# A change to a kernel

A Trainium2 kernel in raw Bass. Each change is traced through the code before it is run; then its result is given, and at the end why.

## The inputs

From the reference program:

~~~python
kernel_name = 'mk_macaron_d2_jaxref_r4_281ae0'
~~~

The reference program's inputs, by name, type and shape:

~~~text
L0_attn_x: float32 [16, 512, 256]
L0_attn_Wqkv: float32 [3, 768, 256]
L0_attn_bqkv: float32 [3, 768]
L0_attn_Wout: float32 [3, 256, 256]
L0_attn_bout: float32 [3, 256]
L0_ffn_W_up: float32 [1024, 256]
L0_ffn_W_down: float32 [256, 1024]
L0_ffn_W_q: float32 [512, 256]
L0_ffn_keys: float32 [4, 64, 2, 64]
L0_ffn_down_embed: float32 [1024, 256]
L0_ffn_up_embed: float32 [1024, 256]
L1_attn_Wq: float32 [256, 256]
L1_attn_Wk: float32 [256, 256]
L1_attn_Wv: float32 [256, 256]
L1_ffn_W_r: float32 [256, 256]
L1_ffn_W_k: float32 [256, 256]
L1_ffn_W_v: float32 [256, 256]
L1_ffn_mu_r: float32 [256]
L1_ffn_mu_k: float32 [256]
~~~

## The kernel

This version passes the check below. Parts that the changes do not touch are left out, as marked.

~~~python
import itertools
from contextlib import ExitStack
import numpy as np
import concourse.bass as bass
from concourse import mybir
from concourse.alu_op_type import AluOpType as ALU
ACT = mybir.ActivationFunctionType
AX = mybir.AxisListType
F32 = mybir.dt.float32
F32R = mybir.dt.float32r
P = 128
B, S, D = 16, 512, 256
N = B * S
DC = D // P
EPS = 1e-5
class Turn:
    def __init__(self, group, step, unroll):
        self.group, self.step, self.unroll = group + step // unroll if step // unroll else group, step % unroll, unroll
# ... lines 19 to 22 left out
    def exists(self, first=0, last=None):
        if not isinstance(self.group, int):
            return True
        n = self.group * self.unroll + self.step
        return n >= first and (last is None or n < last)
    def times(self, per, plus):
        return self.group * (self.unroll * per) + (self.step * per + plus)
    def rows(self, size, offset=0, count=None):
        return bass.ds(self.times(size, offset), size if count is None else count)
class Track:
    def __init__(self, sem, *marks, inc=1):
        self.sem, self.marks, self.inc = sem, marks, inc
    def mark(self, instruction, name=None):
        assert name is None or name in self.marks
        instruction.then_inc(self.sem, self.inc)
    def wait(self, engine, turn, name=None, alone=False):
        at = self.marks.index(name) + 1 if name else len(self.marks)
        n = len(self.marks) * self.inc
        engine.wait_ge(self.sem, turn.times(n, at * self.inc))
        if alone:
            engine.nop(nofuse=True)
# ... lines 44 to 106 left out
class Norm:
    def __init__(self, m, tiles, x_of, half):
        self.tiles, self.x_of, self.half = tiles, x_of, half
        self.bs, self.mv = m.sbuf("bs", 2, tiles, 6), m.sbuf("mv", 2, tiles, 2)
        self.ve, self.rstd = m.sbuf("ve", 2, tiles), m.sbuf("rstd", 2, tiles)
        self.d_ln = m.track("d_ln", "bn", "mv")
        self.g_ln = m.track("g_ln", "ve", "rstd")
        self.d_h = m.track("d_h")
    def statistics(self, dve, t):
        k, x = t.step % 2, self.x_of(t)
        for v in range(self.tiles):
            last = dve.bn_stats(self.bs[:, k, v, :], x[:, v, :])
        self.d_ln.mark(last, "bn")
        self.d_ln.wait(dve, t, "bn", alone=True)
        for v in range(self.tiles):
            last = dve.bn_aggr(self.mv[:, k, v, :], self.bs[:, k, v, :])
        self.d_ln.mark(last, "mv")
    def root(self, pool, t):
        k = t.step % 2
        self.d_ln.wait(pool, t, "mv", alone=True)
        self.g_ln.mark(pool.tensor_scalar(self.ve[:, k, :], self.mv[:, k, :, 1], EPS, None, ALU.add), "ve")
# ... lines 128 to 130 left out
    def scale(self, dve, t, h):
        k, x = t.step % 2, self.x_of(t)
        self.g_ln.wait(dve, t, "rstd")
        for v in range(self.tiles):
            last = dve.tensor_scalar(h[:, v, :], x[:, v, :], self.mv[:, k, v, 0:1],
# ... lines 136 to 140 left out
def row_tiles(a, t):
    return a[t.rows(S), :].rearrange("(v p) d -> p v d", p=P)
# ... lines 143 to 146 left out
V = 2
EC = EXPERTS // P
HALF = EC // 2
def expert_ffn(nc, name, src, dst, w):
    with ExitStack() as ctx:
# ... lines 152 to 222 left out
        norm = Norm(m, V, lambda t: xt[t.step % 4], half)
        shift, a_h = m.sbuf("shift", 2, 2, V), m.track("a_h")
        g_shift = m.track("g_shift", "product", "shift")
        t_hT, a_hT, d_hT = m.track("t_hT"), m.track("a_hT"), m.track("d_hT")
# ... lines 227 to 247 left out
        rows = lambda a, t: a[t.rows(V * P), :].rearrange("(v p) d -> p v d", p=P)
        first, end = Turn(0, 0, unroll), Turn(count // unroll - 1, unroll - 1, unroll)
        with nc.Block() as block:
            @block.sync
            def _(sp):
                def load(t):
                    k = t.step % 4
                    sp.dma_start(xt[k][:], rows(src, t)).then_inc(s_ld[k].sem, 16)
                def store(t):
                    k = t.step % 2
                    d_out.wait(sp, t, "1")
                    sp.dma_start(rows(dst, t), yt[k][:]).then_inc(s_st[k].sem, 16)
# ... lines 260 to 271 left out
            def _(pool):
# ... lines 273 to 301 left out
                def root(t):
                    k = t.step % 2
                    norm.root(pool, t)
                    norm.g_ln.wait(pool, t, "rstd")
                    g_shift.mark(pool.tensor_tensor(shift[:, k, 0, :], norm.mv[:, k, :, 0], norm.rstd[:, k, :], ALU.mult), "product")
                    g_shift.wait(pool, t, "product", alone=True)
# ... lines 308 to 340 left out
            def _(pe):
# ... lines 342 to 350 left out
                def similar(t, v):
                    if v == 0:
                        a_hT.wait(pe, t)
                        d_hT.wait(pe, t)
# ... lines 355 to 452 left out
            def _(act):
                def normed(t):
# ... lines 455 to 459 left out
                    for v in range(V):
                        last = act.activation(h[:, v, :], xt[t.step % 4][:, v, :], ACT.Identity,
                                              bias=shift[:, k, 1, v:v + 1], scale=norm.rstd[:, k, v:v + 1])
# ... lines 463 to 550 left out
            def _(dve):
                def front(t):
                    slot_wait(dve, s_ld, t)
                    norm.statistics(dve, t)
                def turned(t):
                    a_hT.wait(dve, t)
                    x = hT[t.step % 4]
                    d_hT.mark(dve.tensor_tensor(x[1][:].rearrange("p c n -> p (c n)"), p_sim[:],
                                                x[0][:].rearrange("p c n -> p (c n)").bitcast(F32),
                                                ALU.subtract))
                def maxes(t, v, picks):
                    if picks[0] == 0:
                        a_sim.wait(dve, t, str(v), alone=True)
# ... lines 564 to 573 left out
                def best(t, v):
                    g_cand.wait(dve, t, str(v), alone=True)
                    if (t - 1).exists():
                        a_te.wait(dve, t - 1, str(v), alone=True)
# ... lines 578 to 670 left out
def channel_mix(nc, name, src, dst, w):
    with ExitStack() as ctx:
        m = Memory(nc, ctx, name)
        T = S // P
# ... lines 675 to 689 left out
        norm = Norm(m, T, lambda t: xt[t.step % 4], half)
# ... lines 691 to 697 left out
        with nc.Block() as block:
# ... lines 699 to 724 left out
            def _(pool):
                pool.wait_ge(s_z, 2)
                norm.root(pool, Turn(0, 0, unroll))
                norm.root(pool, Turn(0, 1, unroll))
                def step(t):
                    if (t + 2).exists(last=count):
                        norm.root(pool, t + 2)
                turns(pool, count, unroll, step)
            @block.tensor
            def _(pe):
                pe.wait_ge(s_id, 16)
                def turn_h(t):
                    norm.d_h.wait(pe, t)
# ... lines 738 to 774 left out
                        turn_h(t + 1)
                    keys(t)
                    receptance(t)
                    values(t)
                turns(pe, count, unroll, step)
            @block.scalar
            def _(act):
                act.wait_ge(s_z, 1)
                def turned(t):
                    t_hT.wait(act, t)
                    if (t - 1).exists():
                        d_mix.wait(act, t - 1, "xr")
                    a_hT.mark(act.copy(hT[:, :, 1:], p_tr[:]))
                turned(Turn(0, 0, unroll))
                def step(t):
                    if (t + 1).exists(last=count):
                        turned(t + 1)
                    t_k.wait(act, t)
                    if (t - 1).exists():
                        t_v.wait(act, t - 1)
                    a_k.mark(act.activation(ks[:], p_k[:], ACT.Relu), "relu")
                    a_k.wait(act, t, "relu")
                    a_k.mark(act.activation(ks[:], ks[:], ACT.Square), "square")
                    t_r.wait(act, t)
                    if (t - 1).exists():
                        d_out.wait(act, t - 1, "rk")
                    a_r.mark(act.activation(rs[:], p_r[:], ACT.Sigmoid))
                turns(act, count, unroll, step)
            @block.vector
            def _(dve):
                dve.memset(hT[:, :, 0:1], 0.0).then_inc(s_z, 1)
                dve.memset(half[:], -0.5).then_inc(s_z, 1)
                def mix(t):
                    a_hT.wait(dve, t)
                    d_mix.mark(dve.tensor_tensor(diff[:], hT[:, :, 1:], hT[:, :, 0:S], ALU.subtract), "diff")
                    d_mix.wait(dve, t, "diff")
                    for n, out, free, mark in ((1, xk, t_k, "xk"), (0, xr, t_r, "xr")):
                        if (t - 2).exists():
                            free.wait(dve, t - 2)
                        for c in range(DC):
                            last = dve.scalar_tensor_tensor(out=out[t.step % 2][:, c, :], in0=diff[:, c, :], scalar=mu[:, n, c:c + 1],
                                                            in1=hT[:, c, 0:S], op0=ALU.mult, op1=ALU.add)
                        d_mix.mark(last, mark)
                def output(t):
                    t_v.wait(dve, t)
                    a_r.wait(dve, t)
                    if (t - 1).exists():
                        d_out.wait(dve, t - 1, "y")
                    d_out.mark(dve.tensor_tensor(rk[:], p_v[:], rs[:], ALU.mult), "rk")
                    d_out.wait(dve, t, "rk")
                    if (t - 2).exists():
                        slot_wait(dve, s_st, t - 2)
                    d_out.mark(dve.scalar_tensor_tensor(
                        out=yt[t.step % 2][:], in0=rk[:], scalar=0.5, in1=xt[t.step % 4][:],
                        op0=ALU.mult, op1=ALU.add), "y")
                def front(t):
                    slot_wait(dve, s_ld, t)
                    norm.statistics(dve, t)
                    if (t - 1).exists():
                        t_hT.wait(dve, t - 1)
                    norm.scale(dve, t, h)
                front(Turn(0, 0, unroll))
                dve.wait_ge(s_w, 16 * 5)
                mix(Turn(0, 0, unroll))
                front(Turn(0, 1, unroll))
                def step(t):
                    if (t + 1).exists(last=count):
                        mix(t + 1)
                    if (t + 2).exists(last=count):
                        front(t + 2)
                    output(t)
                turns(dve, count, unroll, step)
MH, HD = 16, D // 16
SLOT = 32
BR = 2
SEGS = S // P
BRANCH_WEIGHT = float(np.float32(1) / np.float32(3))
def dilated_attention(nc, name, src, dst, w):
    with ExitStack() as ctx:
        m = Memory(nc, ctx, name)
# ... lines 855 to 860 stand in the diff
        par, qs = m.sbuf("par", 2), m.sbuf("qs", 2)
        bqs = m.sbuf("bqs", 2, BR, DC)
        spread = m.sbuf("spread", DC, P)
        bvr = m.sbuf("bvr", BR, DC, P)
        bo, bos = m.sbuf("bo", BR, D), m.sbuf("bos", 3, D)
        ident, half = m.sbuf("ident", P), m.sbuf("half", 1)
        with ExitStack() as sub:
            load_split(nc, Memory(nc, sub, name + "w"),
                       [(w[n][br, c * P:(c + 1) * P, :], t[br][0][:, c, :], t[br][1][:, c, :], None)
                        for n, t in (("aq", wq), ("ak", wk), ("av", wv))
                        for br in range(BR) for c in range(DC)])
        xt = [m.sbuf(f"xt{k}", SEGS, D) for k in range(2)]
        xb = [m.sbuf(f"xb{k}", SEGS, D) for k in range(2)]
        yt = [m.sbuf(f"yt{k}", SEGS, D) for k in range(2)]
        h = m.sbuf("h", SEGS, D)
        hT = [[m.sbuf(f"hT{r}{k}", DC, S, dt=F32R) for k in "hl"] for r in range(2)]
        qz = [m.sbuf(f"qz{br}", DC, 2, S) for br in range(BR)]
        kT = [m.sbuf(f"kT{br}", DC, S) for br in range(BR)]
        va = [m.sbuf(f"va{br}", SEGS, MH // 2, 4, HD) for br in range(BR)]
        mneg = m.sbuf("mneg", QUAD, QUAD)
        z = [m.sbuf(f"z{k}", QUAD, QUAD) for k in range(2)]
        rz = m.sbuf("rz", SLOT)
        rzT = m.sbuf("rzT", P)
        ex = [m.sbuf(f"ex{k}", QUAD, QUAD, P) for k in range(2)]
        exT = [m.sbuf(f"exT{k}", QUAD, QUAD, P) for k in range(2)]
        rep = m.sbuf("rep", DC, P)
        oT = [[m.sbuf(f"oT{r}{br}", DC, S) for br in range(BR)] for r in range(2)]
        p_s = [m.psum(f"p_s{i}", QUAD, P) for i in range(QUAD)]
        p_t, p_pr = m.psum("p_t", QUAD, P), m.psum("p_pr", 512)
        p_e = [*p_s[0:QUAD - 1], p_t]
        p_vr, p_ox = m.psum("p_vr", 2, D), m.psum("p_ox", 2, D)
        p_v, p_rep = p_vr[:, 0, :], p_vr[:, 1, :].rearrange("p (c n) -> p c n", c=DC)
        p_o = p_ox[:, 0, :].rearrange("p (c n) -> p c n", c=DC)
        p_y, p_h = p_ox[:, 1, 0:P], p_ox[:, 1, P:2 * P]
        s_w, s_id, s_c, s_b = m.sem("s_w"), m.sem("s_id"), m.sem("s_c"), m.sem("s_b")
        rows, units = B, B * UR
        WEIGHT_DMAS = 7
        SETUP = 4
        quads = [str(b) for b in range(QUAD)]
        s_ld = [m.track(f"s_ld{k}", inc=16) for k in range(2)]
        s_st = [m.track(f"s_st{k}", inc=16) for k in range(2)]
        norm = Norm(m, SEGS, lambda r: xt[r.step % 2], half)
        g_xb = m.track("g_xb")
        parts = [str(b) for b in range(UR)]
        t_hT, d_hi, d_hT = (m.track(k, *parts) for k in ("t_hT", "d_hi", "d_hT"))
        t_qk, a_qk, t_v, a_v = (m.track(k) for k in ("t_qk", "a_qk", "t_v", "a_v"))
        t_s, d_max, a_ex, t_ex, d_ex = (m.track(k, *quads) for k in ("t_s", "d_max", "a_ex", "t_ex", "d_ex"))
        d_rz, t_rz, d_rzT = m.track("d_rz"), m.track("t_rz"), m.track("d_rzT")
        t_av, t_rep, a_rep, d_o = (m.track(k) for k in ("t_av", "t_rep", "a_rep", "d_o"))
        t_y, d_y = m.track("t_y", *parts), m.track("d_y", *parts)
        row_of = lambda t: Turn(t.group, t.step // UR, ROWS)
        ur_of = lambda t: t.step % UR
        first_unit, first_row = Turn(0, 0, ROWS * UR), Turn(0, 0, ROWS)
        last_unit = Turn(units // (ROWS * UR) - 1, ROWS * UR - 1, ROWS * UR)
        last_row = Turn(rows // ROWS - 1, ROWS - 1, ROWS)
        def evicted(e, t):
            u, r = ur_of(t), row_of(t)
            next_row, part = part_of(t)
            if next_row.exists(last=rows):
                d_hT.wait(e, next_row, str(part))
            if (r - 1).exists():
# ... lines 922 to 928 stand in the diff
            return a if br == 0 else a.rearrange("p (two k) -> p two k", two=2)
        def segment(a, br, j):
            if br == 0:
                return a[:, j * P:(j + 1) * P]
            return a.rearrange("p (k two) -> p two k", two=2)[:, j // 2, (j % 2) * P:(j % 2 + 1) * P]
        with nc.Block() as block:
            @block.sync
            def _(sp):
                def load(r):
                    sp.dma_start(xt[r.step % 2][:], row_tiles(src, r)).then_inc(s_ld[r.step % 2].sem, 16)
                load(first_row)
                sp.dma_start(ident[:], w["ident"]).then_inc(s_id, 16)
                for t, k in ((bq, "abq"), (bk, "abk"), (bv, "abv"), (par, "parity")):
                    sp.dma_start(t[:], w[k]).then_inc(s_w, 16)
                sp.dma_start(spread[0:SLOT], w["spread"]).then_inc(s_w, 16)
                sp.dma_start(bo[:].rearrange("p r d -> p (r d)"),
                             w["abo"].rearrange("(o r) d -> o (r d)", o=1).to_broadcast([P, BR * D])).then_inc(s_w, 16)
                sp.dma_start(wo[:], w["ao"].rearrange("r (c p) d -> p r c d", p=P)).then_inc(s_w, 16)
                load(first_row + 1)
                def store(r):
                    d_y.wait(sp, r)
                    sp.dma_start(row_tiles(dst, r), yt[r.step % 2][:]).then_inc(s_st[r.step % 2].sem, 16)
                def step(r):
                    if (r + 2).exists(last=rows):
                        norm.d_h.wait(sp, r)
                        g_xb.wait(sp, r)
                        load(r + 2)
                    if (r - 1).exists():
                        store(r - 1)
                turns(sp, rows, ROWS, step)
                store(last_row)
                for k in range(2):
                    sp.wait_ge(s_st[k].sem, 16 * (rows // 2))
            @block.gpsimd
            def _(pool):
                pool.wait_ge(s_c, 1)
                def biased(r):
                    slot_wait(pool, s_ld, r)
                    if (r - 2).exists():
                        d_y.wait(pool, r - 2)
                    for v in range(SEGS):
                        last = pool.tensor_tensor(xb[r.step % 2][:, v, :], xt[r.step % 2][:, v, :], bos[:, 2, :], ALU.add)
                    g_xb.mark(last)
                def scale(r):
                    k = r.step % 2
                    norm.g_ln.wait(pool, r, "rstd", alone=True)
                    if (r - 1).exists():
                        t_hT.wait(pool, r - 1, "7", alone=True)
                    for v in range(SEGS):
                        last = pool.tensor_scalar(h[:, v, :], xt[k][:, v, :], norm.mv[:, k, v, 0:1],
                                                  norm.rstd[:, k, v:v + 1], ALU.subtract, ALU.mult)
                    norm.d_h.mark(last)
                for r in (first_row, first_row + 1):
                    norm.root(pool, r)
                    scale(r)
                pool.wait_ge(s_b, 4)
                biased(first_row)
                def step(t):
# ... lines 987 to 993 stand in the diff
                turns(pool, units, ROWS * UR, step)
            @block.tensor
            def _(pe):
                pe.wait_ge(s_id, 16)
                def turn_h(r, b):
                    norm.d_h.wait(pe, r)
                    v, c = b // DC, b % DC
                    t_hT.mark(pe.transpose(p_h, h[:, v, c * P:(c + 1) * P], ident[:]), str(b))
                def project(t, c):
                    br, j, r = ur_of(t) // SEGS, t.step % SEGS, row_of(t)
                    if c == 0:
                        if br == 0 and j == 0:
                            d_hT.wait(pe, r, "7")
                        if (t - 1).exists():
                            a_qk.wait(pe, t - 1)
                    x, wt, i = hT[r.step % 2], (wq, wk)[j // DC][br], j % DC
                    last = matmul_split(pe, p_pr[:], [a[:, c, i * P:(i + 1) * P] for a in wt],
                                        [a[:, c, :] for a in x], c == 0, c == DC - 1)
                    if c == DC - 1:
                        t_qk.mark(last)
                def value(t):
                    br, j, r = ur_of(t) // SEGS, t.step % SEGS, row_of(t)
                    x = hT[r.step % 2]
                    if (t - 1).exists():
                        a_v.wait(pe, t - 1)
                    for c in range(DC):
                        last = matmul_split(pe, p_v, [segment(a[:, c, :], br, j) for a in x],
                                            [a[:, c, :] for a in wv[br]], c == 0, c == DC - 1)
                    t_v.mark(last)
                def scores(t):
                    br, j = ur_of(t) // SEGS, t.step % SEGS
                    if j == 0:
                        a_qk.wait(pe, t + (SEGS - 1))
                    if (t - 1).exists():
                        a_ex.wait(pe, t - 1, "3")
                        d_ex.wait(pe, t - 1, "2")
                    for c in range(DC):
                        for e in range(2):
                            for i in range(QUAD):
                                lanes = slice(i * SLOT, (i + 1) * SLOT)
                                mm = pe.matmul(p_s[i][:, 2 * c + e, :], qz[br][lanes, c, e, j * P:(j + 1) * P],
                                               kT[br][lanes, c, j * P:(j + 1) * P], start=True, stop=True)
                                if (c, e) == (DC - 1, 1):
                                    t_s.mark(mm, str(i))
                def turn_ex(t, i):
                    a_ex.wait(pe, t, str(i))
                    if i == QUAD - 1 and (t - 1).exists():
                        d_rzT.wait(pe, t - 1)
                    for n in range(QUAD):
                        last = pe.transpose(p_e[i][:, n, :], ex[t.step % 2][:, i, n, :], ident[:])
                    t_ex.mark(last, str(i))
                def turn_rz(t):
                    d_rz.wait(pe, t)
                    d_ex.wait(pe, t, "3")
                    t_rz.mark(pe.transpose(p_t[0:SLOT, 0, :], rz[:], ident[:]))
                def attend(t):
                    br, j = ur_of(t) // SEGS, t.step % SEGS
                    d_ex.wait(pe, t, "3")
                    a_v.wait(pe, t)
                    if (t - 1).exists():
                        d_o.wait(pe, t - 1)
                    evicted(pe, t)
                    for c in range(DC):
                        for odd in range(2):
                            for b in range(QUAD):
                                lhs = va[br][:, j, QUAD * c + b, 2 * odd:2 * odd + 2, :].rearrange("p a d -> p (a d)")
                                last = pe.matmul(p_o[SLOT * b:SLOT * (b + 1), c, :], lhs, exT[t.step % 2][:, b, 2 * c + odd, :],
                                                 start=odd == 0, stop=odd == 1)
                    t_av.mark(last)
                def repeat(t):
                    d_rzT.wait(pe, t)
                    if (t - 1).exists():
                        a_rep.wait(pe, t - 1)
                    if (t + 1 + SEGS).exists(last=units):
                        a_v.wait(pe, t + 1 + SEGS)
                    for c in range(DC):
                        last = pe.matmul(p_rep[:, c, :], spread[0:SLOT, c, :], rzT[0:SLOT, :], start=True, stop=True)
                    t_rep.mark(last)
                def put_out(r, b):
                    v, k = b // 2, b % 2
                    for br in range(BR):
                        for c in range(DC):
                            last = pe.matmul(p_y, oT[r.step % 2][br][:, c, v * P:(v + 1) * P], wo[:, br, c, k * P:(k + 1) * P],
                                             start=br == c == 0, stop=(br, c) == (BR - 1, DC - 1))
                    t_y.mark(last, str(b))
                for b in range(UR):
                    if b:
                        d_hT.wait(pe, first_row, str(b - 1))
                    turn_h(first_row, b)
                pe.wait_ge(s_w, 16 * WEIGHT_DMAS)
                pe.wait_ge(s_c, SETUP)
                d_hT.wait(pe, first_row, "7")
                for br in range(BR):
                    for c in range(DC):
                        last = pe.matmul(p_ox[:, 1, :], bvr[:, br, c, :], wo[:, br, c, :],
                                         start=br == c == 0, stop=(br, c) == (BR - 1, DC - 1))
                last.then_inc(s_b, 1)
                for j in range(SEGS):
# ... lines 1092 to 1103 stand in the diff
                    before, ahead = (t - 1).exists(), (t + SEGS).exists(last=units)
# ... lines 1105 to 1113 stand in the diff
                    turn_ex(t, 0)
                    if before:
                        attend(t - 1)
                        repeat(t - 1)
# ... lines 1118 to 1124 stand in the diff
                        put_out(r - 1, u)
                turns(pe, units, ROWS * UR, step)
                turn_ex(last_unit, 3)
                turn_rz(last_unit)
                attend(last_unit)
                repeat(last_unit)
                d_o.wait(pe, last_unit)
                for b in range(UR):
                    if b:
                        d_y.wait(pe, last_row, str(b - 1))
                    put_out(last_row, b)
            @block.scalar
            def _(act):
                def project(t):
                    br, j = ur_of(t) // SEGS, t.step % SEGS
                    t_qk.wait(act, t)
                    c = j % DC
                    if j < DC:
                        for e in range(2):
                            last = act.activation(placed(qz[br][:, c, e, :], br), natural(p_pr[:], br), ACT.Identity,
                                                  bias=bqs[:, e, br, c:c + 1], scale=qs[:, e:e + 1])
                    else:
                        last = act.activation(placed(kT[br][:, c, :], br), natural(p_pr[:], br), ACT.Identity,
                                              bias=bk[:, br, c:c + 1])
                    a_qk.mark(last)
                def value(t):
                    br, j = ur_of(t) // SEGS, t.step % SEGS
                    t_v.wait(act, t)
                    a_v.mark(act.copy(va[br][:, j, :, 0:4:3, :], p_v.rearrange("p (h two d) -> p h two d", two=2, d=HD)))
                def exps(t, quads):
                    if quads[0] == 0 and (t - 2).exists():
                        t_ex.wait(act, t - 2, "3")
                    for i in quads:
                        d_max.wait(act, t, str(i))
                        for n in range(QUAD):
                            last = act.activation(ex[t.step % 2][:, i, n, :], p_s[i][:, n, :], ACT.Exp,
                                                  bias=mneg[:, i, n:n + 1], accum_out=z[t.step % 2][:, i, n:n + 1])
                        a_ex.mark(last, str(i))
                def repeat(t):
                    t_rep.wait(act, t)
                    if (t - 1).exists():
                        d_o.wait(act, t - 1)
                    a_rep.mark(act.copy(rep[:], p_rep))
                act.wait_ge(s_c, SETUP)
# ... lines 1169 to 1174 stand in the diff
                    if ahead:
                        value(t + SEGS)
# ... lines 1177 to 1184 stand in the diff
            def _(dve):
                dve.memset(half[:], -0.5).then_inc(s_c, 1)
                dve.memset(rz[:], 0.0)
                for br in range(BR):
                    last = dve.memset(va[br][:, :, :, 1:3, :], 0.0)
                last.then_inc(s_c, 1)
                def turn_h(r, b):
                    v, c = b // DC, b % DC
                    t_hT.wait(dve, r, str(b))
                    hi, lo = (x[:, c, v * P:(v + 1) * P] for x in hT[r.step % 2])
                    d_hi.mark(dve.tensor_copy(hi, p_h), str(b))
                    d_hi.wait(dve, r, str(b))
                    d_hT.mark(dve.tensor_tensor(lo, p_h, hi.bitcast(F32), ALU.subtract), str(b))
                def maximum(t, i):
                    t_s.wait(dve, t, str(i))
                    d_max.mark(dve.tensor_reduce(mneg[:, i, :], p_s[i][:], AX.X, ALU.max, negate=True), str(i))
                def turned(t, i):
                    t_ex.wait(dve, t, str(i))
                    if i == 0 and (t - 2).exists():
                        t_av.wait(dve, t - 2)
                    d_ex.mark(dve.tensor_copy(exT[t.step % 2][:, i, :, :], p_e[i][:]), str(i))
                def inverse(t):
                    a_ex.wait(dve, t, "3")
                    if (t - 1).exists():
                        t_rz.wait(dve, t - 1)
                    d_rz.mark(dve.reciprocal(rz[:, 0:MH], z[t.step % 2][:].rearrange("p i n -> p (i n)")))
                def turned_rz(t):
                    t_rz.wait(dve, t)
                    if (t - 1).exists():
                        t_rep.wait(dve, t - 1)
                    d_rzT.mark(dve.tensor_copy(rzT[0:SLOT, :], p_t[0:SLOT, 0, :]))
                def divide(t):
                    br, j = ur_of(t) // SEGS, t.step % SEGS
                    r = row_of(t)
                    a_rep.wait(dve, t)
                    to = oT[r.step % 2][br]
                    if br == 0:
                        to = to[:, :, j * P:(j + 1) * P]
                    else:
                        to = to[:].rearrange("p c (k two) -> p c two k", two=2)[:, :, j // 2, (j % 2) * P:(j % 2 + 1) * P]
                    d_o.mark(dve.tensor_tensor(to, p_o, rep[:], ALU.mult))
                def put_out(r, b):
                    v, cols = b // 2, slice(b % 2 * P, (b % 2 + 1) * P)
                    t_y.wait(dve, r, str(b))
                    if b == 0:
                        g_xb.wait(dve, r)
                        if (r - 2).exists():
                            slot_wait(dve, s_st, r - 2)
                    d_y.mark(dve.scalar_tensor_tensor(out=yt[r.step % 2][:, v, cols], in0=p_y, scalar=BRANCH_WEIGHT,
                                                      in1=xb[r.step % 2][:, v, cols], op0=ALU.mult, op1=ALU.add), str(b))
                def evict(t):
                    u, r = ur_of(t), row_of(t)
                    next_row, part = part_of(t)
                    if next_row.exists(last=rows):
                        t_hT.wait(dve, next_row, str(part))
                    if (r - 1).exists():
                        t_y.wait(dve, r - 1, str(u))
                    if (t - 1).exists():
                        divide(t - 1)
                    if next_row.exists(last=rows):
                        turn_h(next_row, part)
                    if (r - 1).exists():
                        put_out(r - 1, u)
                def statistics(r):
                    slot_wait(dve, s_ld, r)
                    norm.statistics(dve, r)
                def half_statistics(r, k):
                    slot_wait(dve, s_ld, r)
                    for v in (2 * k, 2 * k + 1):
# ... lines 1254 to 1263 stand in the diff
                    turn_h(first_row, b)
                dve.wait_ge(s_w, 16 * WEIGHT_DMAS)
                dve.tensor_copy(bvr[:], bv[:].unsqueeze(3).to_broadcast([P, BR, DC, P]))
                dve.tensor_scalar(qs[:], par[:], HD ** -0.5, None, ALU.mult).then_inc(s_c, 1)
                dve.tensor_tensor(bos[:, 0, :], bo[:, 0, :], bo[:, 1, :], ALU.add).then_inc(s_b, 1)
                dve.wait_ge(s_c, SETUP - 1)
                for e in range(2):
                    last = dve.tensor_scalar(bqs[:, e], bq[:], qs[:, e:e + 1], None, ALU.mult)
                last.then_inc(s_c, 1)
                dve.wait_ge(s_b, 2)
# ... lines 1274 to 1280 stand in the diff
                    before = (t - 1).exists()
                    if before:
                        evict(t - 1)
                        inverse(t - 1)
                    maximum(t, 0)
# ... lines 1286 to 1298 stand in the diff
                evict(last_unit)
                inverse(last_unit)
                turned(last_unit, 3)
                turned_rz(last_unit)
                divide(last_unit)
                for b in range(UR):
                    put_out(last_row, b)
UNSEEN = 1e-9
NB = S // P
def batch_attention(nc, name, src, dst, w):
    scratch = {k: nc.dram_tensor(f"{name}_{k}", (P, B * DC * S), F32, kind="Internal").ap() for k in "qkv"}
    project(nc, name + "p", src, scratch, w)
    attend_batch(nc, name + "s", src, dst, scratch, w)
def project(nc, name, src, scratch, w):
    with ExitStack() as ctx:
        m = Memory(nc, ctx, name)
        wq, wk, wv = ([m.sbuf(f"w{n}{k}", DC, D, dt=F32R) for k in "hl"] for n in "qkv")
        with ExitStack() as sub:
            load_split(nc, Memory(nc, sub, name + "w"),
                       [(w[n][c * P:(c + 1) * P, :], t[0][:, c, :], t[1][:, c, :], None)
                        for n, t in (("bq", wq), ("bk", wk), ("bv", wv)) for c in range(DC)])
        ident, half = m.sbuf("ident", P), m.sbuf("half", 1)
        xt = [m.sbuf(f"xt{k}", NB, D) for k in range(4)]
        h = m.sbuf("h", NB, D)
        hT = [[m.sbuf(f"hT{r}{k}", DC, S, dt=F32R) for k in "hl"] for r in range(2)]
        qT = [m.sbuf(f"qT{k}", DC, S) for k in range(2)]
        kT = [m.sbuf(f"kT{k}", DC, S) for k in range(2)]
        vs = [m.sbuf(f"vs{k}", NB, D) for k in range(2)]
        p_tr, p_q, p_k, p_v = (m.psum(k, DC, S) for k in ("p_tr", "p_q", "p_k", "p_v"))
        s_w, s_c = m.sem("s_w"), m.sem("s_c")
        s_ld = [m.track(f"s_ld{k}", inc=16) for k in range(4)]
        s_q, s_k, s_v = ([m.track(f"s_{n}{k}", inc=16) for k in range(2)] for n in "qkv")
        norm = Norm(m, NB, lambda t: xt[t.step % 4], half)
        t_hT, a_hT, d_hT = m.track("t_hT"), m.track("a_hT"), m.track("d_hT")
        t_q, t_k, t_v = m.track("t_q"), m.track("t_k"), m.track("t_v")
        a_q, a_k, d_v = m.track("a_q"), m.track("a_k"), m.track("d_v")
        count, unroll = B, 8
        first = Turn(0, 0, unroll)
        with nc.Block() as block:
            @block.sync
            def _(sp):
                sp.dma_start(ident[:], w["ident"]).then_inc(s_w, 16)
                def load(t):
                    sp.dma_start(xt[t.step % 4][:], row_tiles(src, t)).then_inc(s_ld[t.step % 4].sem, 16)
                for n in range(3):
                    load(first + n)
                def step(t):
                    if (t + 3).exists(last=count):
                        if (t - 1).exists():
                            norm.d_h.wait(sp, t - 1)
                        load(t + 3)
                    cols = bass.ds(t.times(DC * S, 0), DC * S)
                    for n, written, buf, sems in (("q", a_q, qT, s_q), ("k", a_k, kT, s_k), ("v", d_v, vs, s_v)):
                        written.wait(sp, t)
                        sp.dma_start(scratch[n][:, cols], buf[t.step % 2][:].rearrange("p a b -> p (a b)")
                                     ).then_inc(sems[t.step % 2].sem, 16)
                turns(sp, count, unroll, step)
                for k in range(2):
                    for sems in (s_q, s_k, s_v):
                        sp.wait_ge(sems[k].sem, 16 * (count // 2))
            @block.gpsimd
            def _(pool):
                pool.wait_ge(s_c, 1)
                norm.root(pool, first)
                def step(t):
                    if (t + 1).exists(last=count):
                        norm.root(pool, t + 1)
                turns(pool, count, unroll, step)
            @block.tensor
            def _(pe):
                pe.wait_ge(s_w, 16)
                def turn_h(t):
                    norm.d_h.wait(pe, t)
                    if (t - 1).exists():
                        d_hT.wait(pe, t - 1)
                    for v in range(NB):
                        for c in range(DC):
                            last = pe.transpose(p_tr[:, c, v * P:(v + 1) * P], h[:, v, c * P:(c + 1) * P], ident[:])
                    t_hT.mark(last)
                turn_h(first)
                def step(t):
                    x = hT[t.step % 2]
                    a_hT.wait(pe, t)
                    d_hT.wait(pe, t)
# ... lines 1383 to 1429 left out
            def _(dve):
                dve.memset(half[:], -0.5).then_inc(s_c, 1)
                def front(t):
                    slot_wait(dve, s_ld, t)
                    norm.statistics(dve, t)
                    if (t - 1).exists():
                        t_hT.wait(dve, t - 1)
                    norm.scale(dve, t, h)
                def turned(t):
                    a_hT.wait(dve, t)
                    x = hT[t.step % 2]
                    d_hT.mark(dve.tensor_tensor(x[1][:], p_tr[:], x[0][:].bitcast(F32), ALU.subtract))
# ... lines 1442 to 1690 left out
~~~

## The check

Each version is built for the chip and then run in the instruction-level simulator with its race detector on. The run must end, and the outputs must be finite and agree with the reference within bounds. A version can fail by a data race, a semaphore race, a deadlock, NaN or inf, wrong values, a read of memory that it has not written, or a refusal by the build. The simulator fills memory that was never written with NaN and refuses most reads of bytes that still belong to an earlier tile.

## Change 1, to the kernel above

~~~diff
--- before.py
+++ after.py
@@ -855,6 +855,8 @@
         UR = BR * SEGS
         QUAD = 4
         ROWS = 8
+        AHEAD = SEGS + 1
+        EARLY = SEGS - 1
         wq, wk, wv = ([[m.sbuf(f"w{n}{br}{k}", DC, D, dt=F32R) for k in "hl"] for br in range(BR)] for n in "qkv")
         wo = m.sbuf("wo", BR, DC, D)
         bq, bk, bv = (m.sbuf(k, BR, DC) for k in ("bq", "bk", "bv"))
@@ -922,7 +924,7 @@
                 d_y.wait(e, r - 1, str(u))
         def part_of(t):
             u, r = ur_of(t), row_of(t)
-            return (r + 1, u + SEGS) if u < SEGS else (r + 2, u - SEGS)
+            return (r + 1, u + UR - EARLY) if u < EARLY else (r + 2, u - EARLY)
         def natural(a, br):
             return a if br == 0 else a.rearrange("p (k two) -> p two k", two=2)
         def placed(a, br):
@@ -987,7 +989,6 @@
                     u, r = ur_of(t), row_of(t)
                     if u == 2 and (r + 2).exists(last=rows):
                         norm.root(pool, r + 2)
-                    if u == 3 and (r + 2).exists(last=rows):
                         scale(r + 2)
                     if u == 7 and (r + 1).exists(last=rows):
                         biased(r + 1)
@@ -1092,12 +1093,14 @@
                     for c in range(DC):
                         project(first_unit + j, c)
                     value(first_unit + j)
+                for c in range(DC):
+                    project(first_unit + SEGS, c)
                 pe.wait_ge(s_b, 4)
-                for b in range(SEGS):
+                for b in range(UR - EARLY):
                     if b:
                         d_hT.wait(pe, first_row + 1, str(b - 1))
                     turn_h(first_row + 1, b)
-                d_hT.wait(pe, first_row + 1, "3")
+                d_hT.wait(pe, first_row + 1, str(UR - EARLY - 1))
                 def step(t):
                     u, r = ur_of(t), row_of(t)
                     next_row, part = part_of(t)
@@ -1105,9 +1108,12 @@
                     scores(t)
                     if before:
                         turn_ex(t - 1, 3)
+                    if (t + AHEAD).exists(last=units):
+                        project(t + AHEAD, 0)
+                        project(t + AHEAD, 1)
                     if ahead:
-                        project(t + SEGS, 0)
-                        project(t + SEGS, 1)
+                        if (t - 2).exists():
+                            a_rep.wait(pe, t - 2)
                         value(t + SEGS)
                     if before:
                         turn_rz(t - 1)
@@ -1118,7 +1124,7 @@
                     turn_ex(t, 1)
                     turn_ex(t, 2)
                     if not before:
-                        d_hT.wait(pe, first_row + 1, "3")
+                        d_hT.wait(pe, first_row + 1, str(UR - EARLY - 1))
                     if next_row.exists(last=rows):
                         turn_h(next_row, part)
                     if (r - 1).exists():
@@ -1169,6 +1175,7 @@
                 for j in range(SEGS):
                     project(first_unit + j)
                     value(first_unit + j)
+                project(first_unit + SEGS)
                 def step(t):
                     ahead = (t + SEGS).exists(last=units)
                     exps(t, (0, 1))
@@ -1177,8 +1184,8 @@
                     exps(t, (2, 3))
                     if (t - 1).exists():
                         repeat(t - 1)
-                    if ahead:
-                        project(t + SEGS)
+                    if (t + AHEAD).exists(last=units):
+                        project(t + AHEAD)
                 turns(act, units, ROWS * UR, step)
                 repeat(last_unit)
             @block.vector
@@ -1254,10 +1261,11 @@
                         last = dve.bn_stats(norm.bs[:, r.step % 2, v, :], xt[r.step % 2][:, v, :])
                     if k:
                         norm.d_ln.mark(last, "bn")
-                        norm.d_ln.wait(dve, r, "bn", alone=True)
-                        for v in range(SEGS):
-                            last = dve.bn_aggr(norm.mv[:, r.step % 2, v, :], norm.bs[:, r.step % 2, v, :])
-                        norm.d_ln.mark(last, "mv")
+                def means(r):
+                    norm.d_ln.wait(dve, r, "bn", alone=True)
+                    for v in range(SEGS):
+                        last = dve.bn_aggr(norm.mv[:, r.step % 2, v, :], norm.bs[:, r.step % 2, v, :])
+                    norm.d_ln.mark(last, "mv")
                 statistics(first_row)
                 statistics(first_row + 1)
                 for b in range(UR):
@@ -1274,7 +1282,7 @@
                 dve.tensor_tensor(bos[:, 1, :], p_ox[:, 1, :], bos[:, 0, :], ALU.add).then_inc(s_b, 1)
                 dve.wait_ge(s_b, 3)
                 dve.tensor_scalar(bos[:, 2, :], bos[:, 1, :], BRANCH_WEIGHT, None, ALU.mult).then_inc(s_b, 1)
-                for b in range(SEGS):
+                for b in range(UR - EARLY):
                     turn_h(first_row + 1, b)
                 def step(t):
                     u, r = ur_of(t), row_of(t)
@@ -1286,13 +1294,17 @@
                     if before:
                         turned(t - 1, 3)
                     maximum(t, 1)
+                    if u == 1 and (r + 2).exists(last=rows):
+                        half_statistics(r + 2, 0)
+                    if u == 2 and (r + 2).exists(last=rows):
+                        means(r + 2)
                     if before:
                         turned_rz(t - 1)
                     maximum(t, 2)
                     maximum(t, 3)
                     turned(t, 0)
-                    if u < 2 and (r + 2).exists(last=rows):
-                        half_statistics(r + 2, u)
+                    if u == 1 and (r + 2).exists(last=rows):
+                        half_statistics(r + 2, 1)
                     turned(t, 1)
                     turned(t, 2)
                 turns(dve, units, ROWS * UR, step)
~~~

### Trace

1. The diff, in order.
 - Constants: `AHEAD = SEGS + 1` = 5 and `EARLY = SEGS - 1` = 3, with SEGS 4 and UR 8.
 - `part_of`: the map from unit u to (row, part) of the `h` transposes. It touches `p_h`, `hT`, `h`, `t_hT`, `d_hT`.
 - Pool: `scale(r + 2)` moves from u == 3 to u == 2.
 - PE preamble: one more `project(first_unit + SEGS, c)`, and five row-1 turns instead of four.
 - PE step: `project` runs at t+5, `value` stays at t+4, and a new `a_rep` wait precedes it. The t = 0 wait becomes mark "4".
 - ACT: one more preamble `project`, and `project(t + AHEAD)` in the step.
 - DVE: `means` is split out and run at u == 2. Both `half_statistics` run at u == 1. Five preamble turns.

2. Part counting. `part_of` gives u=0,1,2 → row r+1 parts 5,6,7, and u=3..7 → row r+2 parts 0..4. The preamble supplies row-1 parts 0..4 on PE and on DVE, both by `range(UR - EARLY)` = 5. Row 0 then supplies 5,6,7 of row 1 and 0..4 of row 2; row 1 starts at row 2 part 5. Each part occurs once and in mark order, so `t_hT`, `d_hi`, `d_hT` counts agree. At r=14, u=3 names row 16, and `next_row.exists(last=rows)` drops it on PE, in `evicted` and in `evict`. The t=0 wait on "4" names the last preamble part. Counts close.

3. Is `hT[r % 2]` overwritten while row r is still being read? Row r+2 part 0 is turned at u=3. Row r's last `project` (unit 7, t+5) runs at u=2 and its last `value` (unit 7, t+4) at u=3, earlier in the same PE step than `turn_h(next_row, part)`. DVE writes `hi` only after `t_hT.wait(dve, r, str(b))`. The Trainium skill's TensorE page says MATMULs start and complete in program order, so the transpose's mark covers the `value` matmuls. It closes with no slack.

4. Is `hT` of row r+1 complete at its first read? `project(t+5)` at u=3 is unit 0 of row r+1 and does `d_hT.wait(pe, r, "7")`. Part 7 is turned at PE step u=2 and evicted at the top of DVE step u=3 by `evict(t - 1)`. That evict needs the `t_hT` and `t_y` of PE step u=2, and `a_rep` of unit u=1, which ACT gives at its step u=2. None needs PE step u=3, so there is no cycle. `value` of unit 0 follows at u=4 on the same queue.

5. `qz` and `kT` on ACT, the tightest reuse. At u=3 ACT's `project(t+5)` (br 0, j 0) writes `qz[0][:, 0]`, while `scores` of unit 3 reads it in the same step. PE issues `scores(t)` before `project(t+5)`, and ACT waits `t_qk.wait(act, t)`; PE's in-order completion covers the read. ACT also passed `exps(t, (2, 3))` through `d_max` after `t_s`. `qz[0][:, 1]` is written at u=4 and `kT[0]` at u=5,6. `qz[1][:, 0]` is written at u=7 after the scores of unit 7, and `kT[1]` at u=1,2, before scores of unit 4. `scores` at j=0 waits `a_qk(t+3)`, projected at step t-2. Preamble unit 4 writes `qz[1][:, 0]` before any br-1 scores. Closed.

6. `p_pr` and `t_qk`/`a_qk` in the first trips. The preamble projects units 0..4; step 0 does unit 5 after `a_qk` of unit 4, ACT's last preamble project. At a middle t, `a_qk(t+4)` comes at the end of ACT step t-1, after `repeat(t-2)`, which needs `t_rep(t-2)` from PE step t-1. The last is t=122, unit 127, guarded alike on PE and ACT. 128 marks each; closed.

7. Bank of `p_vr`: `p_v` and `p_rep` are 2 × 256 × 4 = 2048 bytes, one bank. The PSUM page of the Trainium skill calls a PE write against an ACT read there a collision. Can `value(t+4)` meet ACT's `a_rep.mark(act.copy(rep[:], p_rep))` of t-2? `a_rep.wait(pe, t - 2)` orders it directly, also at t=123 where no `project` precedes. At t=0 and 1 no earlier repeat has been issued. The `p_v` reader of t+3 is ordered by `a_v.wait(pe, t - 1)`. The other way, `repeat(t-1)` waits `a_v(t+4)`, which ACT gives between `exps(t, (0, 1))` and `exps(t, (2, 3))`. Does the new wait cycle? `a_rep(t-2)` comes at ACT step t-1 from `t_rep(t-2)` of PE step t-1, all earlier. Closed.

8. `p_ox` bank: `p_o`, `p_y`, `p_h` share it. `attend(t-1)` calls `evicted(pe, t)`, which uses the same new `part_of`, so PE waits the `d_hT` part actually turned in the previous step and `d_y` of the same u. In the preamble PE waits `s_b` 4 first, then alternates each turn with `d_hT`, ending on "4" before the loop. DVE's `divide` still follows the `t_hT` and `t_y` waits of `evict`. Closed.

9. `h` is single. `scale(r+2)` waits `t_hT(r+1, "7")`, marked at PE step u=2; the first read of row r+2 is at u=3 under `norm.d_h.wait(pe, r)`. The Pool call at u=2 needs `mv` from DVE step u=2 and part 7 from PE step u=2. Neither needs Pool's next work, since `biased(r+1)` is at u=7 and is used in the following row. `root` is followed by `g_ln.wait(..., "rstd", alone=True)` at the start of `scale`, so Pool's own result is waited for. Lines 128 to 130 are left out, but their order against `scale` is that wait.

10. Statistics. At u=1 half 0 does tiles 0,1 and half 1 tiles 2,3, with "bn" marked on the last `bn_stats`. At u=2 `means` waits "bn" alone and marks "mv". Two marks per row, alternating, all from DVE; Pool's mark follows. The data: `load(r+2)` follows `d_h(r)` and `g_xb(r)`. `biased(r)` needs `d_y(r-2)`, finished by `evict` at DVE step u=0 of row r, before the u=1 wait; SP's `store(r-2)` needs the same. No cycle. Rewriting `mv[k]` for r+2: Pool and ACT-free readers of row r's copy finished before `d_h(r)`, which DVE reached through `t_hT` of row r.

11. On that last point, "ACT-free" needs correcting: in this function the printed readers of `norm.mv` are Pool's `root` and `scale` only. The conclusion is unchanged. The same chain covers DVE's earlier `bn_stats` reads; `xt` reuse by `load(r+2)` also rests on SP's wait for `g_xb(r)`, since `biased(r)` reads `xt` after `d_h(r)`.

12. Legality: no new operand, shape, buffer or engine appears; `wq` for the extra preamble projection is already loaded, and row 0's `hT` passed `d_hT` "7". SBUF and PSUM totals do not change.

13. Weighing. No fault was found. The riskiest new access is ACT's write of `qz[0][:, 0]` at u=3, closed by `t_qk.wait(act, t)` behind `scores(t)` on PE. Next is `value` against ACT's read of `p_rep`, closed by `a_rep.wait(pe, t - 2)`. The forecast is that the version passes.

Verdict before the run: it passes the check (chance of passing: 90 in 100).

### Result

The version passed the check. It also gave the right result on a Trainium2 chip.

## Why change 1 passed

A near version failed with a data race:

~~~text
PsumBankConflict: PSUM bank conflict (core 0): PE WRITE(a1_p_vr) and the earlier Activation READ(a1_p_vr) both use PSUM bank 6, partitions 0-31, and nothing orders them: the earlier instruction is Activation instruction #3672 and engine PE is only synchronized with Activation instructions through #3671.
Prior Instruction I-29932 : ACT TensorCopy wait:S[a1_d_o]>=121 out=[dt.float32@a1_rep_set:[[256, 128], [1, 256]]] in=[dt.float32@a1_p_vr_set+256:[[512, 128], [1, 256]]]  update:S[a1_a_rep]++1
[cut]
~~~

From that version to this one:

~~~diff
--- before.py
+++ after.py
@@ -1113,4 +1113,6 @@
                         project(t + AHEAD, 1)
                     if ahead:
+                        if (t - 2).exists():
+                            a_rep.wait(pe, t - 2)
                         value(t + SEGS)
                     if before:
~~~

The place most easily broken is the PSUM bank shared by `p_v` and `p_rep`, both views of `p_vr`. PE's `value(t + SEGS)` writes it, and ACT's `act.copy(rep[:], p_rep)` for t-2 reads it.

For t up to 122, `project(t + AHEAD, 0)` waits on `a_qk` of t+4. ACT marks that at the end of its step t-1, after `repeat(t - 2)`, so the copy is covered indirectly. `AHEAD` is 5, so at t = 123 unit 128 does not exist and the projection is skipped. `value` of unit 127 still runs. The old kernel projected at `t + SEGS`, under the same guard as `value`, and so had that cover at t = 123 too.

The near version lacked only `a_rep.wait(pe, t - 2)`. Its message fits that trip exactly: the copy waits `a1_d_o` >= 121, the mark of unit 120, so it is the repeat of unit 121 = 123 - 2. PE was synchronised one ACT instruction short (#3671 against #3672); the PE writer is likely `value` of unit 127, since the message is cut.

The rule is in the message: two engines on one bank and partitions 0-31 with nothing ordering them. The Trainium skill's PSUM page says the same per bank and quadrant, disjoint columns included.

The trace in hindsight. The forecast was right. Step 7 decided it: it put `p_v` and `p_rep` in one 2048-byte bank and named t = 123, "where no `project` precedes", as covered by the new wait. The near version's run confirms that trip. 

Step 13 ranked the `qz` write above this bank; the near version broke at the bank.

Step 9 rested partly on left-out lines inside `root`. The passing runs agree with its conclusion and with the closed doubts on `hT` reuse, the part counts and the new wait's freedom from a cycle.

To carry over. When a projection is moved further ahead than the work beside it, check the last trips where its guard already skips it, and find which of its waits also ordered a neighbour's write to a shared PSUM bank.
